# A change to a kernel

A Trainium2 kernel in raw Bass. Each change is traced through the code before it is run; then its result is given, and at the end why.

## The inputs

From the reference program:

~~~python
kernel_name = 'mk_gnn_resnorm_d4_gnn_r32_0b03c5'
~~~

The reference program's inputs, by name, type and shape:

~~~text
x: float32 [3125, 16]
src: int32 [100000]
dst: int32 [100000]
edge_attr_16: float32 [100000, 16]
edge_attr_2: float32 [100000, 2]
edge_attr_3: float32 [100000, 3]
edge_attr_48: float32 [100000, 48]
L1_gnn_fc0_w1: float32 [48, 48]
L1_gnn_fc0_b1: float32 [48]
L1_gnn_fc0_w2: float32 [48, 320]
L1_gnn_fc0_b2: float32 [320]
L1_gnn_fc1_w1: float32 [48, 48]
L1_gnn_fc1_b1: float32 [48]
L1_gnn_fc1_w2: float32 [48, 320]
L1_gnn_fc1_b2: float32 [320]
L1_gnn_bn0_gs: float32 [16]
L1_gnn_bn0_bs: float32 [16]
L1_gnn_bn0_gv: float32 [4]
L1_gnn_bn1_gs: float32 [16]
L1_gnn_bn1_bs: float32 [16]
L2_gnn_W_enet: float32 [2, 256]
L2_gnn_b_enet: float32 [256]
L2_gnn_W_root: float32 [16, 16]
L2_gnn_bias: float32 [16]
L2_gnn_gamma: float32 [16]
L2_gnn_beta: float32 [16]
L3_gnn_W1: float32 [16, 16]
L3_gnn_b1: float32 [16]
L3_gnn_W2: float32 [16, 16]
L3_gnn_b2: float32 [16]
~~~

## The kernel

This version passes the check below. Parts that the changes do not touch are left out, as marked.

~~~python
from contextlib import ExitStack
import concourse.bass as bass
from concourse import mybir
ALU = mybir.AluOpType
ACT = mybir.ActivationFunctionType
AX = mybir.AxisListType
F32 = mybir.dt.float32
BF16 = mybir.dt.bfloat16
F16 = mybir.dt.float16
I32 = mybir.dt.int32
F32R = mybir.dt.float32r
RMAX = bass.bass_isa.ReduceOp.max
P = 128
N = 3125
E = 100000
D = 16
NB = -(-N // P)
NP_ = NB * P
T = 8
SUP = T * P
NSUP = 98
EP = NSUP * SUP
PAIRS = NSUP // 2
EK = 48
NV = 4
MJ = D + NV
MF = D + 3 * NV
EPS = 1e-5
DUMP = NP_ - 1
NC = 5
NH = NB // NC
CW = NC * P
AT = 7
WPAIR = [[6, 6], [2, 6]]
EH = 64
GPS = (3, 4)
GP = min(GPS)
OA = 5
OC = 3
GE = 7
TE = 2 * T - GE
TAIL = [T - n for n in GPS]
GROUPS = [[2, 2, n - 4] for n in TAIL]
MID = NP_ // 2
R = 4
ROUNDS = NSUP // R
MP = [2 * (MF + 1), 2 * D]
QUADS = PAIRS // 2
GW = NH * 3 * D
AW = NH * D
ABANK = 512 // AW
EW = 6 * D
EBANK = 512 // EW
BIAS = NB - 1
SW = D + NV
assert N > (NB - 1) * P
assert PAIRS % 2 == 1 and NSUP % 2 == 0 and NSUP % R == 2 and EP >= E and NP_ > N
def repeat(ap, axis, n):
    wide = ap.unsqueeze(axis)
    shape = list(wide.shape)
    shape[axis] = n
    return wide.broadcast_to(shape)
def build(nc, a):
    with ExitStack() as ctx:
        def sb(name, shape, dt=F32):
            return ctx.enter_context(nc.sbuf_tensor(name, shape, dt))
        def sem(name):
            return ctx.enter_context(nc.semaphore(name))
        with nc.sbuf_tensor("big", [P, 2, T, NH * MP[0]], F32R) as big, nc.sbuf_tensor("oh5", [P, 2, T, CW], F32R) as oh5:
            pass
        with nc.sbuf_tensor("ahead", [P, 2 * T * (NH * MP[0] + CW) - 2 * T * 6 * D], F32) as ahead, \
                nc.sbuf_tensor("v96_1", [P, 2, T, 2, 3 * D], F32R) as v96_1:
# ... lines 73 to 80 left out
        VW = R * 2 * T * (3 * D + 2) // 2
# ... lines 82 to 90 left out
        dst_f = sb("dst_f", [P, NSUP, T])
        src_i = sb("src_i", [P, NSUP, T], I32)
        src_f = sb("src_f", [P, NSUP, T])
        src_h = sb("src_h", [P, NSUP, T])
# ... lines 95 to 103 left out
        iota_f = sb("iota_f", [P, NP_])
# ... lines 105 to 123 left out
        oh_r = oh5[:, 1, :, :].rearrange("p t n -> p (t n)")[:, 0:2 * SUP]\
            .rearrange("p (b t n) -> p b t n", b=2, t=T)
        oh_h = sb("oh_h", [P, 2, T, NH])
# ... lines 127 to 137 left out
        msg = sb("msg", [P, 2, T, 32])
        parts = [sb(f"parts{l}", [P, 2, T, MP[l]], F32R) for l in range(2)]
        gx = gb[:, :, :, D:2 * D]
        v48 = sb("v48", [P, 2, T, 3 * D])
# ... lines 142 to 157 left out
        row_f = xtf[0:NSUP, 0:SUP]
        row_h = xtf[0:NSUP, SUP:2 * SUP]
        t1 = sb("t1", [P, NB, 32])
        t2 = sb("t2", [P, NB, 32])
        r1 = sb("r1", [P, NB])
        rcd = sb("rcd", [P, NB])
        rcs = sb("rcs", [P, NB])
        dinv = sb("dinv", [P, NB])
        tab = sb("tab", [P, NB, 32])
        hh = sb("hh", [P, NB, D])
        stat = sb("stat", [P, 32])
        sm = sb("sm", [P, 32])
        sv = sb("sv", [P, 32])
        r1_root = sb("r1_root", [P, NB])
        r1_t = sb("r1_t", [P, NB])
        sv_root = sb("sv_root", [P, SW])
        sv_t = sb("sv_t", [P, SW])
        rn_root = xtf[:, 0:NSUP * T]
        rn_t = xtf[:, NSUP * T:2 * NSUP * T]
        ps = ctx.enter_context(nc.psum_tensor("ps", [P, 8, 512], F32))
        psf = ps[:, :, :].rearrange("p b n -> p (b n)")
        TBANK = [0, 1, 2, 3, 4, 6, 7]
        nm_banks = [0, 4, 5]
        s_par = sem("s_par")
        s_pad = sem("s_pad")
        s_dst = sem("s_dst")
        s_src = sem("s_src")
        s_idx0 = sem("s_idx0")
        s_x = sem("s_x")
        s_iota = sem("s_iota")
        s_dve = sem("s_dve")
        s_ext = sem("s_ext")
        s_extp = sem("s_extp")
        s_setup = sem("s_setup")
        s_node = sem("s_node")
        s_tab = sem("s_tab")
        s_tabr = sem("s_tabr")
        s_str = sem("s_str")
        s_sts = sem("s_sts")
        s_nmi = sem("s_nmi")
        s_nmt = sem("s_nmt")
        s_nmc = sem("s_nmc")
        s_nmo = sem("s_nmo")
        s_accd = sem("s_accd")
        s_step = sem("s_step")
        s_th = sem("s_th")
        s_sqi = sem("s_sqi")
        s_sqo = sem("s_sqo")
        s_thi = sem("s_thi")
        s_row = sem("s_row")
        s_rowv = sem("s_rowv")
        s_vtab = sem("s_vtab")
        s_fin = sem("s_fin")
        s_out = sem("s_out")
        oh_ready = [[sem(f"oh_ready{p}_{h}") for h in range(2)] for p in range(2)]
        dl_done = sem("dl_done")
        oc_abs = sem("oc_abs")
        oc_done = sem("oc_done")
        oh_used = [[sem(f"oh_used{p}_{h}") for h in range(2)] for p in range(2)]
        of_abs = {p: sem(f"of_abs{p}") for p in (3, 4)}
        of_ready = {p: sem(f"of_ready{p}") for p in (3, 4)}
        of_used = {p: sem(f"of_used{p}") for p in (3, 4)}
        od_ready = {p: sem(f"od_ready{p}") for p in (3, 4)}
        row_used = [sem(f"row_used{p}") for p in range(2)]
        ea_in = [sem(f"ea_in{r}") for r in range(R)]
        ea_hi = sem("ea_hi")
        ea_rest = sem("ea_rest")
        ea_mid = sem("ea_mid")
        ea_lo = sem("ea_lo")
        idx_in = [[sem(f"idx_in{p}_{b}") for b in range(2 if p < 3 else R)] for p in range(5)]
        gl_in = [[[sem(f"gl_in{p}_{b}_{h}") for h in range(2)] for b in range(2)] for p in range(2)]
        g_in = {p: [sem(f"g_in{p}_{b}") for b in range(2 if p < 3 else R)] for p in (2, 3, 4)}
        s_shift = sem("s_shift")
        s_turn = sem("s_turn")
        vb_in = {p: [sem(f"vb_in{p}_{k}") for k in range(2)] for p in (2, 3, 4)}
        hh_done = {p: sem(f"hh_done{p}") for p in (2, 3, 4)}
        oht_done = {p: sem(f"oht_done{p}") for p in (2, 3, 4)}
        gm_done = {p: sem(f"gm_done{p}") for p in (2, 3, 4)}
# ... lines 236 to 249 left out
        a_done = [sem(f"a_done{l}") for l in range(2)]
        o_done = [sem(f"o_done{l}") for l in range(2)]
        sc_mm = [sem(f"sc_mm{l}") for l in range(2)]
        vp_done = sem("vp_done")
        vh_done = sem("vh_done")
        vl_done = sem("vl_done")
        tabs = [nc.dram_tensor(f"table{p}", (NP_, w), F32, kind="Internal").ap()
                for p, w in enumerate([D, MF, D, 3 * D // 2, 3 * D // 2])]
        tabw = [D, MF, D, 3 * D // 2, 3 * D // 2]
        vtab = nc.dram_tensor("vtab", (NSUP, SUP), F16, kind="Internal").ap()
        vpair = vtab.rearrange("(j b) n -> j (b n)", b=2)
        src_hp = src_h[:, :, :].rearrange("p (j b) t -> p j (b t)", b=2)
        tabk = tabb[:, :, :, :].rearrange("p (h c) k f -> p c k h f", c=NC)
        tabc = tabb[:, :, :, :].rearrange("p (h c) k f -> p c h (k f)", c=NC)
# ... lines 264 to 272 left out
        def load_window(eng, s, table=None):
            word = eng.value_load((win if table is None else table)[0:1, bass.ds(s, 1)], min_val=0, max_val=(1 << 23) - 1)
            lo = eng.snap(word & 31, min_val=0, max_val=NB - 1)
            hi = eng.snap((word >> 5) & 31, min_val=1, max_val=NB)
            off = eng.snap(word >> 10, min_val=0, max_val=4096)
            return lo, hi, off
        @block.sync
        def _(sp):
# ... lines 281 to 299 left out
            def store_table(p):
                sp.wait_ge(s_tabr, p + 1)
                rows = tab[:, :, 0:tabw[p]] if p < 3 else tabbf
                sp.dma_start(tabs[p].rearrange("(q p) f -> p q f", p=P), rows).then_inc(s_tab, 16)
            def load_idx(p, b, s):
                sp.dma_start(idx[:, b, :], gidxv[p][bass.ds(s, 1), :, :].rearrange("o p t -> p (o t)")).then_inc(idx_in[p][b], 16)
            def load_eat(l, b, s):
                sp.dma_start(eat[0:2 * EK, b, 0:SUP // 2], a["eat"][bass.ds(s, 1), :, :].rearrange("o k n -> k (o n)")).then_inc(eat_in[l][b], 16)
            for p in range(2):
                for b in range(2):
# ... lines 310 to 327 left out
            def load_vb(k, j):
                sp.dma_start(vbe[:, k, :], vpair[bass.ds(j, 1), GE * P:2 * SUP].broadcast_to([P, TE * P])).then_inc(vb_in[2][k], 16)
            def refill(i, k):
                sp.wait_ge(g_in[2][k], i * 16 * GE)
                load_idx(2, k, i * 4 + 2 * k)
                sp.wait_ge(oht_done[2], (i * 2 + k - 1) * OC)
                sp.wait_ge(oc_done, i * 2 + k - 1)
                load_vb(k, i * 2 + k)
# ... lines 336 to 346 left out
            def load_tail(p, b, s):
                n = TAIL[b]
                sp.dma_start(vb[:, b, 0:n * P], vtab[bass.ds(s, 1), SUP - n * P:SUP].broadcast_to([P, n * P]))\
                    .then_inc(vb_in[p][b], 16)
# ... lines 351 to 363 left out
                def refill_ring(i, r, more):
                    s = i * R + r
                    if more:
                        sp.wait_ge(g_in[p][r], (i + 1) * 16 * GPS[r % 2])
                        load_idx(p, r, s + R)
                    sp.wait_ge(oht_done[p], s * NC + NC)
                    load_tail(p, r % 2, s + 2)
# ... lines 371 to 382 left out
        def _(pool):
# ... lines 384 to 389 left out
            def rest_of(j, r):
                pool.wait_ge(ea_hi, j + 1)
                nc.gpsimd.tensor_tensor(ea16[:, r, :, :, :], ea16[:, r, :, :, :], vals[:, r, :, :, 0:D],
                                        ALU.subtract).then_inc(ea_rest, 1)
            def low_part(j, r):
                pool.wait_ge(ea_mid, j + 1)
                nc.gpsimd.tensor_tensor(vals[:, r, :, :, 2 * D + 1:3 * D + 1], ea16[:, r, :, :, :],
                                        vals[:, r, :, :, D + 1:2 * D + 1], ALU.subtract).then_inc(ea_lo, 1)
# ... lines 398 to 403 left out
            def gather(p, b, seen):
                pool.sem_inc(s_step, 1)
                pool.wait_ge(idx_in[p][b], seen * 16)
                pool.sem_inc(s_step, 1)
                for t in range(GE if p == 2 else GPS[b % 2]):
                    nc.gpsimd.indirect_dma_start(
                        out=(gb if p == 2 else gr)[:, b, t, 0:tabw[p]], out_offset=None, in_=tabs[p],
                        in_offset=bass.IndirectOffsetOnAxis(ap=idx[:, b, t:t + 1], axis=0)).then_inc(g_in[p][b], 16)
            def gather_half(p, b, seen, h):
                pool.sem_inc(s_step, 1)
                if h == 0:
                    pool.wait_ge(idx_in[p][b], seen * 16)
                    pool.sem_inc(s_step, 1)
                for t in range(h * (T // 2), (h + 1) * (T // 2)):
                    nc.gpsimd.indirect_dma_start(
                        out=gb[:, b, t, 0:tabw[p]], out_offset=None, in_=tabs[p],
                        in_offset=bass.IndirectOffsetOnAxis(ap=idx[:, b, t:t + 1], axis=0)).then_inc(gl_in[p][b][h], 16)
            for p in range(2):
                pool.wait_ge(s_tab, 16 * (p + 1))
# ... lines 423 to 430 left out
            def gather_pair(i, k):
                pool.wait_ge(vp_done, (i * 2 + k) * 6 + 1)
                gather(2, k, i + 1)
# ... lines 434 to 440 left out
                def gather_ring(i, r):
                    pool.wait_ge(sc_done[p], i * R + r + 1)
                    gather(p, r, i + 1)
# ... lines 444 to 449 left out
        def _(act):
            taken = [0]
            def root(out, in_):
                act.wait_ge(s_sqi, taken[0] + 1)
                nc.scalar.activation(out, in_, ACT.Sqrt).then_inc(s_sqo, 1)
                taken[0] += 1
            def node_root():
                root(r1_root[:, :], r1[:, :])
            def stat_root():
                root(sv_root[:, :], sv[:, 0:SW])
            def load_pair(i, r):
                act.wait_ge(ea_lo, i * R + r + 1)
                act.sem_inc(s_turn, 1)
                for b in range(2):
                    nc.scalar.dma_start(ea16[:, r, b, :, :].rearrange("p t f -> p (t f)"),
                                        e16[bass.ds(i * 2 * R + 2 * r + b, 1), :, :].rearrange("o p f -> p (o f)")).then_inc(ea_in[r], 16)
            def high_part(j, r, seen):
                act.wait_ge(ea_in[r], seen * 32)
                act.wait_ge(row_used[0], j + 1)
                nc.scalar.activation(vals[:, r, :, :, 0:D], ea16[:, r, :, :, :], ACT.Copy).then_inc(ea_hi, 1)
            def mid_part(j, r):
                act.wait_ge(ea_rest, j + 1)
                nc.scalar.activation(vals[:, r, :, :, D + 1:2 * D + 1], ea16[:, r, :, :, :], ACT.Copy).then_inc(ea_mid, 1)
# ... lines 473 to 495 left out
            for l in range(2):
                def hidden(s, b):
                    act.wait_ge(h_mm[l], s + 1)
                    nc.scalar.activation(ht[0:EH + EK + 1, b, 0:SUP // 2], ps[0:EH + EK + 1, 5, :], ACT.Relu,
                                         bias=b1[l][0:EH + EK + 1, 0:1]).then_inc(h_act[l], 1)
                def source_onehots(s, b, h):
                    t0, t1 = 4 * h, min(4 * h + 4, AT)
                    for t in range(t0, t1):
                        nc.scalar.activation(oh5[:, b, t, :], iota_f[:, 0:CW], ACT.Abs,
                                             bias=src_n[:, bass.ds(s, 1), t]).then_inc(a_abs[l], 1)
                    act.wait_ge(a_abs[l], s * AT + t1)
                    nc.scalar.activation(oh5[:, b, t0:t1, :], oh5[:, b, t0:t1, :].bitcast(F32),
                                         ACT.Relu, bias=ones[:, 0:1], scale=-1.0).then_inc(a_done[l], 1)
                def step(s, b, first, last):
                    if not first:
                        act.wait_ge(sc_mm[l], s * T - 4)
                    source_onehots(s, b, 0)
                    if not last:
                        if not (first and b == 0):
                            act.wait_ge(w_mm[l], s * 4)
                        hidden(s + 1, 1 - b)
                    if not first:
                        act.wait_ge(sc_mm[l], s * T)
                    source_onehots(s, b, 1)
# ... lines 520 to 533 left out
            def source_onehots(j, i, k):
                act.wait_ge(gm_done[2], j * 3 + 1)
                act.wait_ge(vb_in[2][k], (i + 1) * 16)
                act.sem_inc(s_turn, 1)
                for c in range(OC, NC):
                    nc.scalar.activation(oht[:, k, c, :], vbe[:, k, :], ACT.Abs, bias=pid_c[:, c:c + 1], scale=-1.0).then_inc(oc_abs, 1)
                act.wait_ge(oc_abs, (j + 1) * (NC - OC))
                act.sem_inc(s_turn, 1)
                nc.scalar.activation(oht[:, k, OC:NC, :], oht[:, k, OC:NC, :], ACT.Relu,
                                     bias=ones[:, 0:1], scale=-1.0).then_inc(oc_done, 1)
            def row_copy(s, b, rows):
                act.wait_ge(vl_done, s + 1)
                nc.scalar.activation(v48[:, b, :, 2 * D:3 * D], rows, ACT.Copy).then_inc(vp_done, 1)
            def high_parts(s, k, b):
                act.wait_ge(vp_done, s * 3 + 13)
                act.wait_ge(row_used[1], s + 1)
                nc.scalar.activation(v96[k][:, b, :, 0, :], v48[:, b, :, :], ACT.Copy).then_inc(vh_done, 1)
            def edge_step(j, i, k, ahead):
                act.wait_ge(rd_done, j * 3 + 5)
                act.wait_ge(g_in[2][k], (i + 1) * 16 * GE)
                row_copy(2 * j, 0, gb[:, k, :, 0:D])
                high_parts(2 * j, k, 0)
                act.wait_ge(rd_done, j * 3 + 7)
                row_copy(2 * j + 1, 1, gx[:, k, :, :])
                high_parts(2 * j + 1, k, 1)
                if ahead:
                    source_onehots(j + 2, i + 1, k)
# ... lines 561 to 571 left out
            for p in (3, 4):
                def window_onehots(i, r):
                    s = i * R + r
                    lo, hi, off = load_window(act, s)
                    with act.Fori(lo, hi) as c:
# ... lines 577 to 580 left out
                        for t in range(OA):
                            oh = oh_f[:, bass.ds(turn, 1), t, :].rearrange("p o n -> p (o n)")
                            nc.scalar.activation(oh, iota_h[:, bass.ds(c * P, P)], ACT.Abs,
                                                 bias=dst_f[:, bass.ds(s, 1), t], scale=-1.0).then_inc(of_abs[p], 1)
                        act.wait_ge(of_abs[p], (off + c) * OA + OA)
                        act.sem_inc(s_turn, 1)
# ... lines 587 to 601 left out
        def _(pe):
            def zero_bank(bk):
                return nc.tensor.matmul(ps[:, bk, :], zeros[:, 0:P], zeros[:, :], start=True, stop=False, skip_group_check=True)
            def pair_windows(w, j, rhs_of, out_of):
                lo, hi, off = load_window(pe, j, win2)
                with pe.Fori(lo, hi) as c:
                    c = nc.s_assert_within(c, 0, NB - 1, skip_runtime_bounds_check_because="a block index out of the window table")
                    out = out_of(c)
                    for h in range(2):
                        pe.wait_ge(oh_ready[w][h], off + c + 1)
                        for t in range(T):
                            mm = nc.tensor.matmul(out, oh_r[:, h, t, :], rhs_of(h, t),
                                                  start=False, stop=False, skip_group_check=True)
                        mm.then_inc(oh_used[w][h], 1)
            def partition_sum(k):
                pe.wait_ge(s_str, k + 1)
                nc.tensor.matmul(ps[:, 5, 0:32], ones[:, :], stat[:, :], start=True, stop=True,
                                 skip_group_check=True).then_inc(s_sts, 1)
            def node_product(k, rows, n, wts):
                F = P // n
# ... lines 622 to 624 left out
                def group_products(j):
                    pe.wait_ge(s_nmc, nm_banks[k] + j + 1)
                    for u in range(4 * j, min(4 * j + 4, groups)):
                        m = min(n, NB - u * n)
                        mm = nc.tensor.matmul(ps[:, 5, 64 + u * n * D:64 + (u * n + m) * D], xt[0:m * F, u, :],
                                              wts[0:m * F, 0:m * D], start=True, stop=True, skip_group_check=True)
                    return mm
# ... lines 632 to 649 left out
            def mean_step(j, r):
# ... lines 651 to 661 left out
                nc.tensor.matmul(ps[:, 6, 0:32], zeros[:, 0:P], zeros[:, 0:32], start=True, stop=True)\
                    .then_inc(row_used[0], 1)
            with pe.Fori(0, PAIRS // R) as i:
                for r in range(R):
# ... lines 666 to 669 left out
            for l in range(2):
                W = NH * MP[l]
# ... lines 672 to 678 left out
                def scatter_tile(s, b, t):
                    if t % 4 == 0:
                        pe.wait_ge(o_done[l], s * 2 + (t // 4 + 1))
                        pe.wait_ge(a_done[l], s * 2 + (t // 4 + 1))
                    if t == AT:
                        pe.wait_ge(l_done[l], s * 2 + 2)
                    for c in range(NC):
                        out = ps[:, c, 0:W] if l == 0 else ps[:, c // 3, (c % 3) * W:(c % 3 + 1) * W]
                        mm = nc.tensor.matmul(out, oh5[:, b, t, c * P:(c + 1) * P], big[:, b, t, 0:W],
                                              start=False, stop=False, skip_group_check=True)
                    mm.then_inc(sc_mm[l], 1)
                def hidden(s, b, n):
                    pe.wait_ge(eat_in[l][b], n * 16)
                    nc.tensor.matmul(ps[:, 5, :], w1[l][:, :], eat[:, b, 0:SUP // 2],
                                     start=True, stop=True).then_inc(h_mm[l], 1)
                def weights(s, b, t, first):
                    if t == 0:
                        pe.wait_ge(h_act[l], s + 1)
                    back = 1 if l == 0 else 2
                    if t % 2 == 0 and not (first and b == 0 and t // 2 < back):
                        pe.wait_ge(p_done[l], s * 4 + (t // 2 + 1 - back))
                    c = t % 2
                    mm = nc.tensor.matmul(ps[:, WPAIR[l][t // 2 % 2] + c, 0:MJ * D],
                                          ht[:, b, (t // 2) * P:(t // 2 + 1) * P], w2[l][:, c, :], start=True, stop=True)
                    if t % 2 == 1:
                        mm.then_inc(w_mm[l], 1)
                def step(s, b, n, first, last):
                    for g in range(T // 2):
                        weights(s, b, 2 * g, first)
                        weights(s, b, 2 * g + 1, first)
                        for t in (2 * g, 2 * g + 1):
                            if t < 4 and not first:
                                scatter_tile(s - 2, b, t + 4)
                            if t >= 4 and not (first and b == 0):
                                scatter_tile(s - 1, 1 - b, t - 4)
                        if g == 2 and not last:
                            pe.wait_ge(h_act[l], s + 1)
                            hidden(s + 1, 1 - b, n + b)
# ... lines 717 to 753 left out
            def edge_step(j, i, k, ahead):
                if ahead:
                    for g in range(3):
                        gather_rows(j + 1, 1 - k, g)
                pe.wait_ge(vl_done, j * 2 + 4)
                pair_windows(1, j, lambda b, t: v96[k][:, b, t, :, :].rearrange("p h f -> p (h f)"),
                             lambda c: psf[:, bass.ds(pe.snap(c * EW + ((c * 52) >> 8) * (512 - EBANK * EW),
                                                              min_val=0, max_val=5 * 512 - EW), EW)])
                nc.tensor.matmul(ps[:, 4, 480:512], zeros[:, 0:P], zeros[:, 0:32], start=False, stop=False, skip_group_check=True)\
                    .then_inc(row_used[1], 2)
            for g in range(3):
                gather_rows(0, 0, g)
# ... lines 766 to 774 left out
            for p in (3, 4):
# ... lines 776 to 780 left out
                def sums_of(c):
                    at = pe.snap(c * AW + ((c * 43) >> 8) * (512 - ABANK * AW), min_val=0, max_val=5 * 512 - AW)
                    return at
                def gather_tiles(s, b):
                    pe.wait_ge(oht_done[p], s * NC + NC)
                    for g in range(3):
                        if GROUPS[b][g] == 0:
                            continue
                        pe.wait_ge(mk_done[p], s * 3 + (g + 1))
                        for t in range(2 * g, 2 * g + GROUPS[b][g]):
                            for c in range(NC):
                                mm = nc.tensor.matmul(ps[:, 5 + g, (t % 2) * GW:(t % 2 + 1) * GW],
                                                      oht[:, b, c, t * P:(t + 1) * P], tabc[:, c, :, :],
                                                      start=(c == 0), stop=(c == NC - 1), skip_group_check=True)
                        mm.then_inc(gm_done[p], 2 if g == 1 and GROUPS[b][2] == 0 else 1)
                def idle_matmul():
                    return nc.tensor.matmul(ps[:, 4, 480:512], zeros[:, 0:P], zeros[:, 0:32], start=False, stop=False,
                                            skip_group_check=True)
                def scatter_tiles(at, ohs, r):
                    for t in range(T):
                        if t < GPS[r % 2]:
                            mm = nc.tensor.matmul(psf[:, bass.ds(at, 3 * D)], ohs(t), gr[:, r, t, 0:3 * D // 2].bitcast(BF16),
                                                  start=False, stop=False, skip_group_check=True)
                        else:
                            for n in range(3):
                                mm = nc.tensor.matmul(psf[:, bass.ds(at, AW)], ohs(t), mk[:, r % 2, t - GPS[r % 2], n * AW:(n + 1) * AW],
                                                      start=False, stop=False, skip_group_check=True)
                    return mm
                def step(i, r, ahead):
                    s = i * R + r
                    if ahead:
                        gather_tiles(s + 1, 1 - r % 2)
                    lo, hi, off = load_window(pe, s)
                    pe.wait_ge(g_in[p][r], (i + 1) * 16 * GPS[r % 2])
                    pe.wait_ge(mk_done[p], s * 3 + 6)
                    with pe.Fori(lo, hi) as c:
                        c = nc.s_assert_within(c, 0, NB - 1, skip_runtime_bounds_check_because="a block index out of the window table")
                        turn = pe.snap((off + c) & (R - 1), min_val=0, max_val=R - 1)
                        pe.wait_ge(of_ready[p], off + c + 1)
                        pe.wait_ge(od_ready[p], off + c + 1)
                        scatter_tiles(sums_of(c), lambda t: oh_f[:, bass.ds(turn, 1), t, :].rearrange("p o n -> p (o n)"), r)                            .then_inc(of_used[p], 1)
                    idle_matmul().then_inc(sc_done[p], 1)
                gather_tiles(0, 0)
# ... lines 824 to 832 left out
        def _(dve):
            V = nc.vector
            chain = [0]
            def link(ins):
                chain[0] += 1
                ins.then_inc(s_dve, 1)
                dve.wait_ge(s_dve, chain[0])
            def bc(ap, n):
                return repeat(ap, len(ap.shape), n)
            roots = [1]
            def square_root(v, root, tmp, k):
                dve.wait_ge(s_sqo, k)
                link(V.tensor_scalar(tmp, root, 1e-30, None, ALU.max))
                link(V.reciprocal(tmp, tmp))
                link(V.scalar_tensor_tensor(out=tmp, in0=tmp, scalar=0.5, in1=v, op0=ALU.mult, op1=ALU.mult))
                link(V.scalar_tensor_tensor(out=root, in0=root, scalar=0.5, in1=tmp, op0=ALU.mult, op1=ALU.add))
# ... lines 849 to 859 left out
            dve.wait_ge(s_iota, 2)
            link(V.tensor_copy(iota_f[:, :], iota_i[:, :]))
            link(V.tensor_copy(iota_8[:, :, :], bc(iota_f[:, 0:P], T)))
            link(V.tensor_scalar(base_f[:, :], iota_f[:, 0:NB], float(P), None, ALU.mult))
            link(V.tensor_copy(pid_f[:, :], pid_i[:, :]))
            link(V.tensor_scalar(ident[:, :], iota_f[:, 0:P], pid_f[:, 0:1], None, ALU.is_equal))
            link(V.tensor_scalar(node_id[:, :], iota_f[:, 0:NB], float(P), pid_f[:, 0:1], ALU.mult, ALU.add))
            link(V.tensor_scalar(mask[:, :], node_id[:, :], float(N), None, ALU.is_lt))
            dve.wait_ge(s_dst, 16)
            link(V.tensor_copy(dst_f[:, :, :], dst_i[:, :, :]))
            link(V.tensor_scalar(neg_dst[:, :, :], dst_f[:, :, :], -1.0, None, ALU.mult))
            link(V.tensor_reduce(ext[:, 0, :], dst_f[:, :, :], AX.X, ALU.max))
            V.tensor_reduce(ext[:, 1, :], neg_dst[:, :, :], AX.X, ALU.max).then_inc(s_ext, 1)
            dve.wait_ge(s_extp, 1)
# ... lines 874 to 877 left out
            link(V.tensor_reduce(blk2[:, 0, :], blk[:, 0, :].rearrange("p (j b) -> p j b", b=2), AX.X, ALU.max))
            link(V.tensor_reduce(blk2[:, 1, :], blk[:, 1, :].rearrange("p (j b) -> p j b", b=2), AX.X, ALU.min))
            for bl, table, n in ((blk, win, NSUP), (blk2, win2, PAIRS)):
                cn, cu, wf = cnt_w[:, 0:n], cum_w[:, 0:n], win_f[:, 0:n]
                link(V.tensor_tensor(cn, bl[:, 0, :], bl[:, 1, :], ALU.subtract))
                link(V.tensor_scalar(cn, cn, 1.0, None, ALU.add))
                link(V.tensor_tensor_scan(cu, ones[:, 0:n], cn, 0.0, ALU.mult, ALU.add))
                link(V.tensor_tensor(cu, cu, cn, ALU.subtract))
                link(V.tensor_tensor(cu, cu, bl[:, 1, :], ALU.subtract))
                link(V.tensor_scalar(wf, bl[:, 0, :], 32.0, 32.0 + 1024.0 * BIAS, ALU.mult, ALU.add))
                link(V.tensor_tensor(wf, wf, bl[:, 1, :], ALU.add))
                link(V.tensor_scalar(cu, cu, 1024.0, None, ALU.mult))
                link(V.tensor_tensor(wf, wf, cu, ALU.add))
                link(V.tensor_copy(table[:, :], wf))
            for w in range(2):
                for h in range(2):
                    dve.sem_inc(oh_ready[w][h], BIAS)
            link(V.memset(sv[:, :], 1.0))
            V.memset(sm[:, :], 0.0).then_inc(s_setup, 1)
            def one_sup(ap3, s):
                return ap3[:, bass.ds(s, 1), :].rearrange("p o t -> p (o t)")
            def pair_onehots(w, j, bounds):
                lo, hi, off = bounds
                with dve.Fori(lo, hi) as c:
                    c = nc.s_assert_within(c, 0, NB - 1, skip_runtime_bounds_check_because="a block index out of the window table")
                    for h in range(2):
                        dve.wait_ge(oh_used[w][h], off + c + 1)
                        cols = repeat(iota_f[:, bass.ds(c * P, P)], 1, T)
                        V.tensor_tensor(oh_r[:, h, :, :], bc(one_sup(dst_f, j * 2 + h), P), cols,
                                        ALU.is_equal).then_inc(oh_ready[w][h], 1)
            dve.sem_inc(dl_done, BIAS)
            with dve.Fori(0, PAIRS) as j:
                lo, hi, off = load_window(dve, j, win2)
                with dve.Fori(lo, hi) as c:
                    c = nc.s_assert_within(c, 0, NB - 1, skip_runtime_bounds_check_because="a block index out of the window table")
                    for h in range(2):
                        dve.wait_ge(oh_ready[0][h], off + c)
                    V.tensor_scalar(dst_l[:, :, :], dst_f[:, bass.ds(j * 2, 2), :], base_f[:, bass.ds(c, 1)], None,
                                    ALU.subtract).then_inc(dl_done, 1)
                    dve.wait_ge(dl_done, off + c + 1)
                    for h in range(2):
                        dve.wait_ge(oh_used[0][h], off + c + 1)
                        V.tensor_tensor(oh_p[:, h, :, :], repeat(dst_l[:, h, :], 1, P), iota_8[:, :, :],
                                        ALU.is_equal).then_inc(oh_ready[0][h], 1)
            def layer_norm(xx):
                link(V.tensor_reduce(r1[:, :], xx, AX.X, ALU.add))
                link(V.scalar_tensor_tensor(out=xx, in0=bc(r1[:, :], D), scalar=-1.0 / D, in1=xx, op0=ALU.mult, op1=ALU.add))
                link(V.tensor_tensor(t2[:, :, 0:D], xx, xx, ALU.mult))
                link(V.tensor_reduce(r1[:, :], t2[:, :, 0:D], AX.X, ALU.add))
                roots[0] += 1
                V.tensor_scalar(r1[:, :], r1[:, :], 1.0 / D, EPS, ALU.mult, ALU.add).then_inc(s_sqi, 1)
                square_root(r1[:, :], r1_root[:, :], r1_t[:, :], roots[0])
                link(V.reciprocal(r1[:, :], r1_root[:, :]))
                link(V.tensor_tensor(xx, xx, bc(r1[:, :], D), ALU.mult))
            def table_parts(rows):
                link(V.tensor_copy(tabb[:, :, 0, :], rows))
                link(V.tensor_tensor(t2[:, :, 0:D], rows, tabb[:, :, 0, :], ALU.subtract))
                link(V.tensor_copy(tabb[:, :, 1, :], t2[:, :, 0:D]))
                link(V.tensor_tensor(t2[:, :, 0:D], t2[:, :, 0:D], tabb[:, :, 1, :], ALU.subtract))
                link(V.tensor_copy(tabb[:, :, 2, :], t2[:, :, 0:D]))
            stats = [0]
            def node_sum(src, n):
                V.tensor_reduce(stat[:, 0:n], src.rearrange("p q f -> p f q"), AX.X, ALU.add).then_inc(s_str, 1)
                stats[0] += 1
                dve.wait_ge(s_sts, stats[0])
            def over_nodes(ap, f):
                return repeat(ap, 1, NB)
            def mask_nodes(xx):
                last = xx[:, NB - 1, :]
                link(V.tensor_tensor(last, last, mask[:, NB - 1:NB].broadcast_to([P, D]), ALU.mult))
            def centred(xx):
                link(V.tensor_scalar(sm[:, 0:D], ps[:, 5, 0:D], 1.0 / N, None, ALU.mult))
                link(V.tensor_tensor(xx, xx, over_nodes(sm[:, 0:D], D), ALU.subtract))
                mask_nodes(xx)
                link(V.tensor_tensor(t2[:, :, 0:D], xx, xx, ALU.mult))
                node_sum(t2[:, :, 0:D], D)
                roots[0] += 1
                V.tensor_scalar(sv[:, 0:D], ps[:, 5, 0:D], 1.0 / N, EPS, ALU.mult, ALU.add).then_inc(s_sqi, 1)
                square_root(sv[:, 0:SW], sv_root[:, :], sv_t[:, :], roots[0])
                link(V.reciprocal(sv[:, 0:SW], sv_root[:, :]))
            def scaled(xx, g, b_):
                link(V.tensor_tensor(sv[:, 0:D], sv[:, 0:D], par[:, g, :], ALU.mult))
                link(V.tensor_tensor(xx, xx, over_nodes(sv[:, 0:D], D), ALU.mult))
                link(V.tensor_tensor(xx, xx, over_nodes(par[:, b_, :], D), ALU.add))
            def batch_norm(xx, g, b_):
                node_sum(xx, D)
                centred(xx)
                scaled(xx, g, b_)
# ... lines 966 to 1001 left out
            link(V.reciprocal(rnf, rnf))
            link(V.tensor_tensor(rv, rv, bc(rnf, 3), ALU.mult))
            roots[0] += 1
            for l in range(2):
                p = l
                W = MF if l == 0 else D
                L = W + 1 if l == 0 else W
                J_ = MJ if l == 0 else D
                m0 = NV if l == 0 else 0
                def products_of(s, b, g, first):
                    dve.wait_ge(w_mm[l], s * 4 + g + 1)
                    if g % 2 == 0 and not (first and b == 0):
                        dve.wait_ge(r_done[l], s * 2 + (g // 2 - 1))
                    xin = gb[:, b, 2 * g:2 * g + 2, 0:D] if l == 0 else gb[:, b, 2 * g:2 * g + 2, 12:32]
                    k = WPAIR[l][g % 2]
                    wv = ps[:, k:k + 2, 0:MJ * D].rearrange("p t (j i) -> p t j i", j=J_)
                    pv = prod[:, 2 * g:2 * g + 2, :].rearrange("p t (j i) -> p t j i", j=J_)
                    V.tensor_tensor(pv, wv, repeat(xin, 2, J_), ALU.mult).then_inc(p_done[l], 1)
                def reduce_half(s, b, h, first):
                    dve.wait_ge(p_done[l], s * 4 + 2 * h + 2)
                    if not first:
                        dve.wait_ge(m_lo[l], s * 2 + (h - 3))
                    pv = prod[:, 4 * h:4 * h + 4, :].rearrange("p t (j i) -> p t j i", j=J_)
                    V.tensor_reduce(msg[:, b, 4 * h:4 * h + 4, 0:J_], pv, AX.X, ALU.add).then_inc(r_done[l], 1)
                def vectors(s, b, h):
                    dve.wait_ge(r_done[l], s * 2 + h + 1)
                    rh = rhat[:, bass.ds(s, 1), 4 * h:4 * h + 4, :].rearrange("p o t c -> p (o t) c")
                    V.tensor_tensor(msg[:, b, 4 * h:4 * h + 4, MJ:MJ + 12].rearrange("p t (j c) -> p t j c", c=3),
                                    bc(msg[:, b, 4 * h:4 * h + 4, 0:NV], 3), repeat(rh, 2, NV),
                                    ALU.mult).then_inc(q_done[l], 1)
                def split_half(s, b, h, early):
                    if l == 0:
                        dve.wait_ge(q_done[l], s * 2 + h + 1)
                    else:
                        dve.wait_ge(r_done[l], s * 2 + h + 1)
                    if not early:
                        dve.wait_ge(o_done[l], s * 2 + (h - 3))
                    V.tensor_copy(parts[l][:, b, 4 * h:4 * h + 4, 0:W],
                                  msg[:, b, 4 * h:4 * h + 4, m0:m0 + W]).then_inc(m_hi[l], 1)
                def low_half(s, b, h):
                    dve.wait_ge(m_hi[l], s * 2 + h + 1)
                    V.tensor_tensor(parts[l][:, b, 4 * h:4 * h + 4, L:L + W], msg[:, b, 4 * h:4 * h + 4, m0:m0 + W],
                                    parts[l][:, b, 4 * h:4 * h + 4, 0:W].bitcast(F32), ALU.subtract).then_inc(m_lo[l], 1)
                def spread_half(s, b, h, early):
                    dve.wait_ge(l_done[l], s * 2 + 1)
                    dve.wait_ge(m_lo[l], s * 2 + h + 1)
                    if not early:
                        dve.wait_ge(sc_mm[l], s * T + (4 * h - 4))
                    V.tensor_tensor(big[:, b, 4 * h:4 * h + 4, 0:NH * MP[l]].rearrange("p t (h f) -> p t h f", h=NH),
                                    repeat(parts[l][:, b, 4 * h:4 * h + 4, :].bitcast(F32), 2, NH),
                                    bc(oh_h[:, b, 4 * h:4 * h + 4, :], MP[l]), ALU.mult).then_inc(o_done[l], 1)
                def step(s, b, n, first):
                    prior = not (first and b == 0)
                    dve.wait_ge(gl_in[p][b][0], n * 16 * (T // 2))
                    def first_vectors(h):
                        rh = rhat[:, s, 4 * h:4 * h + 4, :]
                        link(V.tensor_tensor(vprod[:, 4 * h:4 * h + 4, :, :],
                                             gb[:, b, 4 * h:4 * h + 4, 0:12].rearrange("p t (j c) -> p t j c", c=3),
                                             repeat(rh, 2, NV), ALU.mult))
                        link(V.tensor_reduce(gb[:, b, 4 * h:4 * h + 4, 28:32], vprod[:, 4 * h:4 * h + 4, :, :], AX.X, ALU.add))
                    if l == 1 and first:
                        first_vectors(0)
                    elif l == 1:
                        dve.wait_ge(gl_in[p][b][1], n * 16 * (T // 2))
                        rh = rhat[:, bass.ds(s, 1), :, :].rearrange("p o t c -> p (o t) c")
                        V.tensor_tensor(vprod[:, :, :, :], gb[:, b, :, 0:12].rearrange("p t (j c) -> p t j c", c=3),
                                        repeat(rh, 2, NV), ALU.mult).then_inc(q_done[l], 1)
                        dve.wait_ge(q_done[l], s * 2 + 1)
                        V.tensor_reduce(gb[:, b, :, 28:32], vprod[:, :, :, :], AX.X, ALU.add).then_inc(q_done[l], 1)
                        dve.wait_ge(q_done[l], s * 2 + 2)
                    products_of(s, b, 0, first)
                    if prior:
                        split_half(s - 1, 1 - b, 1, first)
                        spread_half(s - 1, 1 - b, 0, first)
                    products_of(s, b, 1, first)
                    if prior:
                        low_half(s - 1, 1 - b, 1)
                    if not first:
                        dve.wait_ge(o_done[l], s * 2 - 2)
                    V.tensor_tensor(oh_h[:, b, :, :], bc(one_sup(src_h, s), NH), repeat(iota_f[:, 0:NH], 1, T),
                                    ALU.is_equal).then_inc(l_done[l], 1)
                    if not first:
                        dve.wait_ge(sc_mm[l], s * T)
                    V.tensor_scalar(oh5[:, b, AT, :], iota_f[:, 0:CW], src_v[:, bass.ds(s, 1), AT], None,
                                    ALU.is_equal).then_inc(l_done[l], 1)
                    reduce_half(s, b, 0, first)
                    dve.wait_ge(gl_in[p][b][1], n * 16 * (T // 2))
                    if l == 1 and first:
                        first_vectors(1)
                        dve.sem_inc(q_done[l], 2)
                    products_of(s, b, 2, first)
                    if l == 0:
                        vectors(s, b, 0)
                    if prior:
                        spread_half(s - 1, 1 - b, 1, first)
                    products_of(s, b, 3, first)
                    split_half(s, b, 0, first)
                    reduce_half(s, b, 1, first)
                    low_half(s, b, 0)
                    if l == 0:
                        vectors(s, b, 1)
# ... lines 1103 to 1112 left out
                if l == 0:
                    t1c = t1[:, :, :].rearrange("p (h c) f -> p c h f", c=NC)
                    rcc = rcs[:, :].rearrange("p (h c) -> p c h", c=NC)
                    av = ps[:, 0:NC, 0:NH * MP[0]].rearrange("p c (h f) -> p c h f", h=NH)
                    link(V.tensor_scalar(rcc, av[:, :, :, MF], 1.0, None, ALU.max))
                    link(V.tensor_copy(t1c[:, :, :, 0:MF], av[:, :, :, 0:MF]))
                    link(V.tensor_tensor(t1c[:, :, :, 0:MF], t1c[:, :, :, 0:MF], av[:, :, :, MF + 1:2 * MF + 1], ALU.add))
                    link(V.reciprocal(rcs[:, :], rcs[:, :]))
                    link(V.tensor_tensor(rcs[:, :], rcs[:, :], mask[:, :], ALU.mult))
                    link(V.tensor_tensor(t1[:, :, 0:MF], t1[:, :, 0:MF], bc(rcs[:, :], MF), ALU.mult))
                    link(V.tensor_scalar(tab[:, :, 12:MF], t1[:, :, 0:D], 0.25, None, ALU.mult))
                    link(V.tensor_scalar(tab[:, :, 0:12], t1[:, :, D:MF], 0.25 * 3.0 ** 0.5, None, ALU.mult))
# ... lines 1125 to 1161 left out
            def node_product(k, n, meanwhile):
                F = P // n
# ... lines 1164 to 1180 left out
            def scaled_table(res):
                link(V.tensor_tensor(tab[:, :, 0:D], res, bc(dinv[:, :], D), ALU.mult))
                table_parts(tab[:, :, 0:D])
                dve.sem_inc(s_tabr, 1)
            def source_onehots(j, i, k):
                dve.wait_ge(mk_done[2], j * 3 + 1)
                nodes = src_hp[:, bass.ds(j, 1), GE:2 * T].rearrange("p o t -> p (o t)")
                V.tensor_tensor(oh_e[:, k, :, :], bc(nodes, NH), repeat(iota_f[:, 0:NH], 1, TE),
                                ALU.is_equal).then_inc(hh_done[2], 1)
                dve.wait_ge(gm_done[2], j * 3 + 1)
                dve.wait_ge(vb_in[2][k], (i + 1) * 16)
                for c in range(OC):
                    V.tensor_scalar(oht[:, k, c, :], vbe[:, k, :], pid_c[:, c:c + 1], None,
                                    ALU.is_equal).then_inc(oht_done[2], 1)
            def edge_network():
# ... lines 1196 to 1199 left out
                def edge_products(s, b, rows):
                    dve.wait_ge(vl_done, s + 1)
                    for k in range(2):
                        ek = ea2[:, bass.ds(s, 1), :, k].rearrange("p o t -> p (o t)")
                        V.tensor_tensor(v48[:, b, :, k * D:(k + 1) * D], rows, bc(ek, D), ALU.mult).then_inc(vp_done, 1)
                def low_parts(s, k, b):
                    dve.wait_ge(vp_done, s * 3 + 13)
                    dve.wait_ge(vh_done, s + 1)
                    V.tensor_tensor(v96[k][:, b, :, 1, :], v48[:, b, :, :], v96[k][:, b, :, 0, :].bitcast(F32),
                                    ALU.subtract).then_inc(vl_done, 1)
                def select_rows(j, k, g):
                    dve.wait_ge(gm_done[2], j * 3 + g + 5)
                    if g == 0:
                        dve.wait_ge(rd_done, j * 3 + 1)
                        dve.wait_ge(hh_done[2], j + 1)
                    first, n, bank = ((0, 1, 7), (1, 4, 5), (5, 4, 6))[g]
                    V.tensor_tensor(mkf[:, k, first:first + n, :].rearrange("p t (h f) -> p t h f", h=NH),
                                    ps[:, bank, 0:n * AW].rearrange("p (t h f) -> p t h f", t=n, h=NH),
                                    bc(oh_e[:, k, first:first + n, :], D), ALU.mult).then_inc(mk_done[2], 1)
                    dve.wait_ge(mk_done[2], j * 3 + g + 5)
                    if g == 0:
                        dve.wait_ge(vp_done, j * 6 + 4)
                    rows = gb[:, k, GE:T, 0:D] if g == 0 else gx[:, k, first - 1:first - 1 + n, :]
                    V.tensor_reduce(rows, mkf[:, k, first:first + n, :].rearrange("p t (h f) -> p t f h", h=NH),
                                    AX.X, ALU.add).then_inc(rd_done, 1)
                def step(j, i, k, ahead):
                    s = i * 4 + 2 * k
                    select_rows(j, k, 0)
                    dve.wait_ge(g_in[2][k], (i + 1) * 16 * GE)
                    dve.wait_ge(rd_done, j * 3 + 5)
                    edge_products(s, 0, gb[:, k, :, 0:D])
                    select_rows(j, k, 1)
                    low_parts(s, k, 0)
                    select_rows(j, k, 2)
                    dve.wait_ge(rd_done, j * 3 + 7)
                    edge_products(s + 1, 1, gx[:, k, :, :])
                    if ahead:
                        source_onehots(j + 2, i + 1, k)
                    bounds = load_window(dve, j, win2)
                    low_parts(s + 1, k, 1)
                    pair_onehots(1, j, bounds)
                for k in range(2):
                    source_onehots(k, 0, k)
                with dve.Fori(0, QUADS - 1) as i:
                    for k in range(2):
                        step(i * 2 + k, i, k, True)
                step(PAIRS - 3, QUADS - 1, 0, True)
                step(PAIRS - 2, QUADS - 1, 1, False)
                step(PAIRS - 1, QUADS, 0, False)
            def tile_onehots(p, s, b, n, first):
                if not first:
                    dve.wait_ge(mk_done[p], s * 3)
                m = TAIL[b]
                V.tensor_tensor(oh_h[:, b, 0:m, :], bc(one_sup(src_h, s)[:, T - m:T], NH), repeat(iota_f[:, 0:NH], 1, m),
                                ALU.is_equal).then_inc(hh_done[p], 1)
                if not first:
                    dve.wait_ge(gm_done[p], s * 3)
                dve.wait_ge(vb_in[p][b], n * 16)
                for c in range(NC):
                    V.tensor_scalar(oht[:, b, c, 0:m * P], vb[:, b, 0:m * P], pid_c[:, c:c + 1], None,
                                    ALU.is_equal).then_inc(oht_done[p], 1)
            def convolution(p):
                dve.sem_inc(mk_done[p], 3)
                def select_rows(s, b):
                    dve.wait_ge(sc_done[p], s + 3)
                    dve.wait_ge(hh_done[p], s + 1)
                    for g in range(3):
                        n = GROUPS[b][g]
                        if n == 0:
                            continue
                        dve.wait_ge(gm_done[p], s * 3 + (g + 4))
                        V.tensor_tensor(mk[:, b, 2 * g:2 * g + n, :].rearrange("p t (h n) -> p t h n", h=NH),
                                        ps[:, 5 + g, 0:n * GW].rearrange("p (t h n) -> p t h n", t=n, h=NH),
                                        bc(oh_h[:, b, 2 * g:2 * g + n, :], 3 * D), ALU.mult).then_inc(mk_done[p], 2 if g == 1 and GROUPS[b][2] == 0 else 1)
                def window_onehots(s, bounds):
                    lo, hi, off = bounds
                    with dve.Fori(lo, hi) as c:
                        c = nc.s_assert_within(c, 0, NB - 1, skip_runtime_bounds_check_because="a block index out of the window table")
                        turn = dve.snap((off + c) & (R - 1), min_val=0, max_val=R - 1)
                        dve.wait_ge(of_used[p], off + c + 1)
                        oh = oh_f[:, bass.ds(turn, 1), OA:T, :].rearrange("p o t n -> p (o t) n")
                        V.tensor_tensor(oh, bc(one_sup(dst_f, s)[:, OA:T], P), repeat(iota_h[:, bass.ds(c * P, P)], 1, T - OA),
                                        ALU.is_equal).then_inc(od_ready[p], 1)
                def step(i, r, more):
                    s = i * R + r
                    if more:
                        tile_onehots(p, s + 2, r % 2, i * 2 + (r // 2 + 2), False)
                    if more or r == 0:
                        bounds = load_window(dve, s + 1)
                        select_rows(s + 1, 1 - r % 2)
                        window_onehots(s + 1, bounds)
# ... lines 1291 to 1313 left out
                    def shift_nodes():
                        link(V.tensor_scalar(iota_h[:, :], iota_f[:, :], -float(MID), None, ALU.add))
                        link(V.tensor_scalar(dst_f[:, :, :], dst_f[:, :, :], -float(MID), None, ALU.add))
                        dve.sem_inc(s_shift, 1)
# ... lines 1318 to 1352 left out
def kernel(**inputs):
# ... lines 1354 to 1358 left out
    def pad_rows(v, n, fill=0):
        out = np.full((n,) + v.shape[1:], fill, v.dtype)
        out[:v.shape[0]] = v
        return out
# ... lines 1363 to 1391 left out
    def diagonal(w, n):
        k, f = w.shape
        out = np.zeros((n * k, n * f), w.dtype)
        for i in range(n):
            out[i * k:(i + 1) * k, i * f:(i + 1) * f] = w
        return out
# ... lines 1398 to 1407 left out
    for name, v in arrays.items():
        v = np.ascontiguousarray(v)
        feeds[f"in_{name}"] = v
        aps[name] = nc.dram_tensor(f"in_{name}", v.shape, mb.dt.from_np(v.dtype), kind="ExternalInput").ap()
    aps["out"] = nc.dram_tensor("out_x", (N, D), mb.dt.float32, kind="ExternalOutput").ap()
# ... lines 1413 to 1416 left out
~~~

## The check

Each version is built for the chip and then run in the instruction-level simulator with its race detector on. The run must end, and the outputs must be finite and agree with the reference within bounds. A version can fail by a data race, a semaphore race, a deadlock, NaN or inf, wrong values, a read of memory that it has not written, or a refusal by the build. The simulator fills memory that was never written with NaN and refuses most reads of bytes that still belong to an earlier tile.

## Change 1, to the kernel above

~~~diff
--- before.py
+++ after.py
@@ -176,6 +176,7 @@
         rn_t = xtf[:, NSUP * T:2 * NSUP * T]
         ps = ctx.enter_context(nc.psum_tensor("ps", [P, 8, 512], F32))
         psf = ps[:, :, :].rearrange("p b n -> p (b n)")
+        dst_p = ps[:, 7, 480:512].rearrange("p (k b t) -> p k b t", k=2, b=2)
         TBANK = [0, 1, 2, 3, 4, 6, 7]
         nm_banks = [0, 4, 5]
         s_par = sem("s_par")
@@ -211,6 +212,7 @@
         s_out = sem("s_out")
         oh_ready = [[sem(f"oh_ready{p}_{h}") for h in range(2)] for p in range(2)]
         dl_done = sem("dl_done")
+        dp_done = sem("dp_done")
         oc_abs = sem("oc_abs")
         oc_done = sem("oc_done")
         oh_used = [[sem(f"oh_used{p}_{h}") for h in range(2)] for p in range(2)]
@@ -896,14 +898,14 @@
             V.memset(sm[:, :], 0.0).then_inc(s_setup, 1)
             def one_sup(ap3, s):
                 return ap3[:, bass.ds(s, 1), :].rearrange("p o t -> p (o t)")
-            def pair_onehots(w, j, bounds):
+            def pair_onehots(w, k, bounds):
                 lo, hi, off = bounds
                 with dve.Fori(lo, hi) as c:
                     c = nc.s_assert_within(c, 0, NB - 1, skip_runtime_bounds_check_because="a block index out of the window table")
                     for h in range(2):
                         dve.wait_ge(oh_used[w][h], off + c + 1)
                         cols = repeat(iota_f[:, bass.ds(c * P, P)], 1, T)
-                        V.tensor_tensor(oh_r[:, h, :, :], bc(one_sup(dst_f, j * 2 + h), P), cols,
+                        V.tensor_tensor(oh_r[:, h, :, :], bc(dst_p[:, k, h, :], P), cols,
                                         ALU.is_equal).then_inc(oh_ready[w][h], 1)
             dve.sem_inc(dl_done, BIAS)
             with dve.Fori(0, PAIRS) as j:
@@ -1233,11 +1235,14 @@
                     select_rows(j, k, 2)
                     dve.wait_ge(rd_done, j * 3 + 7)
                     edge_products(s + 1, 1, gx[:, k, :, :])
+                    dve.wait_ge(row_used[1], j * 2 + 2)
+                    V.tensor_copy(dst_p[:, k, :, :], dst_f[:, bass.ds(j * 2, 2), :]).then_inc(dp_done, 1)
                     if ahead:
                         source_onehots(j + 2, i + 1, k)
                     bounds = load_window(dve, j, win2)
                     low_parts(s + 1, k, 1)
-                    pair_onehots(1, j, bounds)
+                    dve.wait_ge(dp_done, j + 1)
+                    pair_onehots(1, k, bounds)
                 for k in range(2):
                     source_onehots(k, 0, k)
                 with dve.Fori(0, QUADS - 1) as i:
~~~

### Trace

1. The diff, hunk by hunk.
   - New view `dst_p`: PSUM bank 7, columns 480:512, shaped as k=2, b=2, t=8.
   - New semaphore `dp_done`.
   - `pair_onehots` takes `k`; its in0 becomes `dst_p[:, k, h, :]` instead of the SBUF `dst_f` slice. The output `oh_r` is unchanged.
   - DVE `step` gains a wait `row_used[1] >= 2j+2`, a `tensor_copy` of 2x8 values into bank 7 with `dp_done` +1, and a wait `dp_done >= j+1` before `pair_onehots(1, k, bounds)`.

2. Shapes and legality. 2·2·8 = 32 columns, which fits 480:512. The copy writes fp32 to PSUM from SBUF; 4-byte writes by VectorE are allowed. The is_equal reads one PSUM input (`dst_p`) and one SBUF input (`iota_f`), within the limit of one PSUM tensor input. `bc(..., P)` gives [P, 8, 128], matching `cols` and `oh_r[:, h]`. Nothing for the build to refuse here.

3. Values. Slot k at step j gets `dst_f[:, 2j:2j+2, :]`; the reader with h=0,1 sees supers 2j and 2j+1, exactly the old operand. The calls use k = 0,1 alternately, then `PAIRS - 3 = 46` with 0, 47 with 1, 48 with 0. The copies make `dp_done` 1 at j=0, 25 at j=24 and 49 at j=48, equal to the waits. Every read has its own write before it. `shift_nodes` changes `dst_f` only after the edge steps.

4. Can the new wait hang? PE adds 2 to `row_used[1]` per edge step. ACT `high_parts(2j+1)` already needs `row_used[1] >= 2j+2` before `low_parts(s + 1)` can run. At j=0 that is 2, at j=24 it is 50. DVE waits here before it has supplied anything for pair j, while PE's step j-1 needs `pair_onehots` of j-1, which DVE has issued. No cycle shows. The initial credit lies in unprinted lines, but ACT needs the same value.

5. Who else uses bank 7 in this phase? DVE `select_rows` has `((0, 1, 7), (1, 4, 5), (5, 4, 6))[g]`, so g=0 reads bank 7, columns 0:AW. With NB=25, NH=5, AW=80. The PE producer is `gather_rows(.., 0)`, whose body is partly left out; the reader shows that its product lands in bank 7. Pair windows use EW=96, five per bank, banks 0..4 only. The bytes 0:80 and 480:512 are disjoint, so data are not overwritten. A start flag there clears written bits, not data, and the DVE values survive it.

6. Is bank 7 kept free of PE while DVE touches `dst_p`? PE at step j runs `gather_rows(j + 1, 1 - k, g)` for g=0..2, then `pe.wait_ge(vl_done, j * 2 + 4)`, then the windows. Take j=10. DVE's copy waits `row_used[1] >= 22`, which PE's last matmul of step 8 raises. PE's bank 7 gather for pair 11 stands at the start of step 10: the very event that releases the copy also precedes that gather.

7. Does DVE wait for that gather before its copy or first read? Its `gm_done` waits: `select_rows(10, g)` needs 35, 36, 37. `select_rows(0, 0)` needs 5 and the first gather supplies one, so 4 is initial credit; gather (11, 0) gives 38. `source_onehots(12)` needs 37. Neither reaches 38. In `pair_onehots` the first window waits `oh_used` for work of pair 9. So DVE is never behind the gather for pair 11.

8. Could unseen waits of `gather_rows` put the gather after the reads instead? PE issues it before `pair_windows(1, 10, ...)`. DVE's second window at the same h needs `oh_used` from that later PE work, so holding the gather until all reads finish would block where a pair has two or more windows. For a wait to cover even the first reads it would have to follow `oh_ready`, and no printed role of the gather needs that; `dp_done` is new and only DVE waits on it.

9. Consequence. The copy and the first `dst_p` reads share bank 7 with a TensorE write, all partitions. The Trainium skill's PSUM page says a TensorE write against a VectorE read or write in one bank and quadrant collides even at disjoint columns, and must be guarded by bank.

10. Neighbours on DVE: the copy reads `dst_f`, written long before; `pair_onehots` of j-2 read the same slot, and its products are consumed by PE before `row_used` reaches the 2j+2 of step j, so slot reuse is ordered. The later `low_parts` does not touch bank 7.

11. Weighing: values, counts and operands hold. The fault first met is the unordered bank 7 access, between the gather of pair j+1 and the new copy or the first one-hot reads of pair j, as early as j=0. The forecast is a PSUM bank conflict reported as a data race; the remaining doubt is the unprinted body of `gather_rows`.

Verdict before the run: it fails with a data race (chance of passing: 12 in 100).

### Result

The version failed with a data race.

~~~text
PsumBankConflict: PSUM bank conflict (core 0): DVE WRITE(ps) and the earlier PE WRITE(ps) both use PSUM bank 7, partitions 0-31, and nothing orders them: the earlier instruction is PE instruction #10994 and engine DVE is only synchronized with PE instructions through #10979.
Prior Instruction I-4600 :  PE Matmult out=[dt.float32@ps_set+3584:[[4096, 128], [1, 80]]] in=[dt.bfloat16@tabb_set+224:[[1200, 128], [240, 5], [1, 16]], dt.bfloat16@oht_set+10368:[[11520, 128], [1, 128]]] start_tensor_calc=False stop_tensor_calc=True tile_size=(128, 128) tile_position=(0, 0)  update:S[gm_done2]++1
Current Instruction I-8146 : DVE TensorCopy out=[dt.float32@ps_set+4064:[[4096, 128], [1, 16]]] in=[dt.float32@dst_f_set:R[DVE_tmp_8151][[784, 128], [1, 16]]]  update:S[dp_done]++1
~~~

## Trying a fix

Steps 6, 7 and 9 found this: PE I-4600 (#10994, `gm_done2`) is the bank 7 gather for pair 1, DVE I-8146 is pair 0's `dst_p` copy. DVE must wait for `gm_done[2] >= 3j+8`, except at pair 48, which has no gather after it.

~~~diff
--- before.py
+++ after.py
@@ -1225,5 +1225,5 @@
                     V.tensor_reduce(rows, mkf[:, k, first:first + n, :].rearrange("p t (h f) -> p t f h", h=NH),
                                     AX.X, ALU.add).then_inc(rd_done, 1)
-                def step(j, i, k, ahead):
+                def step(j, i, k, ahead, more=True):
                     s = i * 4 + 2 * k
                     select_rows(j, k, 0)
@@ -1237,4 +1237,6 @@
                     edge_products(s + 1, 1, gx[:, k, :, :])
                     dve.wait_ge(row_used[1], j * 2 + 2)
+                    if more:
+                        dve.wait_ge(gm_done[2], j * 3 + 8)
                     V.tensor_copy(dst_p[:, k, :, :], dst_f[:, bass.ds(j * 2, 2), :]).then_inc(dp_done, 1)
                     if ahead:
@@ -1251,5 +1253,5 @@
                 step(PAIRS - 3, QUADS - 1, 0, True)
                 step(PAIRS - 2, QUADS - 1, 1, False)
-                step(PAIRS - 1, QUADS, 0, False)
+                step(PAIRS - 1, QUADS, 0, False, False)
             def tile_onehots(p, s, b, n, first):
                 if not first:
~~~

The copy and all `dst_p` reads of pair j now follow gather (j+1, 0). Gather (j+2, 0) follows PE's `oh_ready` waits, hence those reads. Pair 47 waits for 149, which the gather for pair 48 supplies; pair 48 skips the wait. The new risk is a deadlock through an unprinted wait in `gather_rows`, but the one-hots and bank reads that it likely needs are issued earlier, so a pass is likely. Chance of passing: 88 in 100.

The patched version passed the check.

The run confirms that the patched order and counts hold; it was not run on a chip. The patch cures the fault: copy and reads lie between two bank 7 gathers. The wait and copy could also stand after `low_parts(s + 1, k, 1)`. "pair 1" and "pair 0" overread the message, which shows buffer 1 and slot 0. The exception for pair 48 was not tested alone.

## Why change 1 failed

The deciding rule is from the Trainium skill's PSUM page: different engines must be ordered per bank and quadrant, disjoint columns or not. Before the change, DVE touched bank 7 in this phase in `select_rows`, behind `gm_done[2]`, and the one-hots read `dst_f` in SBUF.

The fault can also show on the chip (not run): if the accesses overlap in time, the page reports `PSUM_COLLISION` and mostly dropped VectorE writes.

The trace in hindsight. The forecast was right. Steps 6, 7 and 9 decided it: a release by `row_used[1]` that does not cover the gather, the count 37 against 38 for pair 10, and the bank rule.

Step 4 is false in "before it has supplied anything for pair j": `low_parts(s, k, 0)` and `edge_products` of pair j precede the wait. Its no-hang finding stands.

Step 7 is false in "DVE is never behind the gather for pair 11": a second window's `oh_used` wait follows PE's first window, hence that gather. Step 8 says so itself; the copy and first reads remain exposed.

Steps 5 to 8 rested partly on the left-out `gather_rows` body. The message settles that no wait there orders the gather against the copy. In the patched version one wait before the copy covers the first reads too.

To carry over. When a change parks data in unused columns of a PSUM bank, check each access to them against every access that another engine (TensorE, VectorE or ScalarE) makes to that bank and quadrant, reads included, as well as the next iteration's prefetch, and find the semaphore that orders them.
